# A change to a kernel

A Trainium2 kernel in raw Bass. Each change is traced through the code before it is run; then its result is given, and at the end why.

## The inputs

The reference program's inputs, by name, type and shape:

~~~text
x: float32 [256, 1024]
src: int32 [8192]
dst: int32 [8192]
L0_gnn_W_hh: float32 [2048, 1024]
L0_gnn_b_hh: float32 [1024]
L0_gnn_W_oo: float32 [2048, 1024]
L0_gnn_b_oo: float32 [1024]
L0_gnn_W_ho: float32 [2048, 1024]
L0_gnn_b_ho: float32 [1024]
L0_gnn_W_a: float32 [1024, 1]
L0_gnn_b_a: float32 [1]
L0_gnn_W_hn: float32 [2048, 1024]
L0_gnn_b_hn: float32 [1024]
L0_gnn_W_on: float32 [2048, 1024]
L0_gnn_b_on: float32 [1024]
L0_ffn_hasher_w: float32 [32, 1024]
L0_ffn_keys: float32 [256, 32]
L0_ffn_values_down: float32 [256, 1024, 32]
L0_ffn_values_up: float32 [256, 32, 1024]
L0_ffn_scale: float32 [1]
~~~

## The kernel

This version passes the check below. Parts that the changes do not touch are left out, as marked.

~~~python
from contextlib import ExitStack
import concourse.bass as bass
from concourse import mybir
from concourse.alu_op_type import AluOpType as ALU
F32 = mybir.dt.float32
F32R = mybir.dt.float32r
BF16 = mybir.dt.bfloat16
F16 = mybir.dt.float16
I32 = mybir.dt.int32
U32 = mybir.dt.uint32
ACT = mybir.ActivationFunctionType
RMAX = bass.bass_isa.ReduceOp.max
P = 128
N = 256
NT = N // P
D = 1024
C = D // P
HALF = 512
NH = 64
PADN = N + 2 * NH
PADZ = N + NH
E = 8192
ET = E // P
FIRST_TILE = [0, 1, 6, ET]
BATCH = 2 * P
NB = E // BATCH
XP = 256
PD = 32
TOPK = 4
GX = 16
NG = XP // GX
UNIT = 4096
WUNITS = 20
POOL_UNITS = [(0, 7), (1, 7), (0, 8)]
SLOT_W = WUNITS // 2
LAST = SLOT_W + NG
EPS = 1e-5
NEVER = -3.0e38
BLOCKS = GX * PD // P
def gnn_ffn(nc, x, src, dst, W_hh, b_hh, W_oo, b_oo, W_ho, b_ho, W_a, b_a, W_hn, b_hn, W_on, b_on,
            hasher_w, keys, values_down, values_up, scale, out):
    ctx = ExitStack()
    with ctx:
        def sb(name, shape, dt=F32, where=ctx):
            return where.enter_context(nc.sbuf_tensor(name, shape, dt))
        def sem(name):
            return ctx.enter_context(nc.semaphore(name))
# ... lines 48 to 50 left out
        xt = sb("xt", [P, NT, D])
        nf = sb("nf", [P, NT, D])
        nT_hi = sb("nT_hi", [P, C, PADN], F32R)
        nT_lo = sb("nT_lo", [P, C, PADN], F32R)
        iota = sb("iota", [P, N])
        node = sb("node", [P, 2])
        ident = sb("ident", [P, P])
        ones = sb("ones", [P, P])
        sel = sb("sel", [5, 5, P])
        bias = sb("bias", [5, D])
        segmax = sb("segmax", [P, N])
        segall = sb("segall", [P, N])
        logit = sb("logit", [P, ET])
# ... lines 64 to 68 left out
        idx_col = sb("idx_col", [P, 2, ET])
        hashT = sb("hashT", [P, C, PD])
        keysT = sb("keysT", [PD, XP])
# ... lines 72 to 74 left out
        mv = sb("mv", [P, NT, 2])
        ln = sb("ln", [P, 6, NT])
        with ExitStack() as early:
            idx_rows = sb("idx_rows", [ET, 2, P], I32, early)
            idx_rowf = sb("idx_rowf", [ET, 2, P], F32, early)
            hash_w = sb("hash_w", [PD, D], F32, early)
            keys_n = sb("keys_n", [P, NT, PD], F32, early)
        with ExitStack() as edge:
            tab_hi = sb("tab_hi", [P, 4, D], F32R, edge)
            tab_lo = sb("tab_lo", [P, 4, D], F32R, edge)
            onehot = sb("onehot", [P, 2, 4, BATCH], F32R, edge)
            idx_b = sb("idx_b", [P, 2, 2, BATCH], I32, edge)
            wa_b = sb("wa_b", [P, D], F32, edge)
            junk = sb("junk", [P, D], BF16, edge)
            pen = sb("pen", [P, N], F32, edge)
        with ExitStack() as late:
            zT_hi = sb("zT_hi", [P, C, PADZ], F32R, late)
            zT_lo = sb("zT_lo", [P, C, PADZ], F32R, late)
            junk2 = sb("junk2", [P, 2, N], F32, late)
            iota16 = sb("iota16", [P, N], F16, late)
            oh_src = sb("oh_src", [P, 2, N], F16, late)
            oh_dst = sb("oh_dst", [P, 2, 2, N], F16, late)
# ... lines 97 to 108 left out
        gw = sb("gw", [P, NT, GX * PD])
        gT_hi = sb("gT_hi", [P, BLOCKS, N], F32R)
        gT_lo = sb("gT_lo", [P, BLOCKS, N], F32R)
        ps = ctx.enter_context(nc.psum_tensor("ps", [P, 8 * HALF], F32))
        def bank(b, n=1):
            return ps[:, b * HALF:(b + n) * HALF]
        turned_cn = [bank(4 + 2 * t, 2).rearrange("p (c n) -> p c n", c=C) for t in range(NT)]
        high_cn = bank(4, 4).rearrange("p (c n) -> p c n", c=C)
        x_loaded = [sem(f"x_loaded{t}") for t in range(NT)]
        idx_loaded = sem("idx_loaded")
        small_loaded = sem("small_loaded")
        edge_loaded = sem("edge_loaded")
        batch_loaded = [sem(f"batch_loaded{s}") for s in range(2)]
        loaded = [sem(f"loaded{s}") for s in range(2)]
        hi_ready = [sem(f"hi_ready{s}") for s in range(2)]
        lo_ready = [sem(f"lo_ready{s}") for s in range(2)]
        used = [sem(f"used{s}") for s in range(2)]
        consts = sem("consts")
        pool_chain = sem("pool_chain")
        chain = sem("chain")
        var_ready = sem("var_ready")
        root_ready = sem("root_ready")
        norm_ready = sem("norm_ready")
        turned = sem("turned")
        turned_hi = sem("turned_hi")
        turned_lo = sem("turned_lo")
        idx_float = sem("idx_float")
        smallT = sem("smallT")
        small_ready = sem("small_ready")
        table_done = sem("table_done")
        tabhi_ready = sem("tabhi_ready")
        tablo_ready = sem("tablo_ready")
        onehot_ready = sem("onehot_ready")
        gathered = sem("gathered")
        pen_ready = sem("pen_ready")
        dot_done = sem("dot_done")
# ... lines 145 to 167 left out
        gThi_ready = sem("gThi_ready")
        gTlo_ready = sem("gTlo_ready")
        summed = sem("summed")
        out_ready = sem("out_ready")
        stored = sem("stored")
        def pair_of(i):
            return i % 4 if i < FIRST_TILE[2] else (i - FIRST_TILE[2]) % 4
        def rows(w, half, quarter):
            v = w[half * D:(half + 1) * D, :].rearrange("(p c) n -> p c n", c=C)
            return v[:, 4 * quarter:4 * quarter + 4, :]
        unit_source = [rows(w, h, q) for w in (W_hh, W_oo, W_ho) for h in range(2) for q in range(2)]
        unit_source += [rows(w, h, q) for h in range(2) for w in (W_hn, W_on) for q in range(2)]
        down_v = values_down.rearrange("n (p c) w -> p n (c w)", c=C)
        up_v = values_up.rearrange("n w d -> (n w) d").rearrange("(b q) d -> q b d", q=P)
        raw_down = raw[:, 0, :].rearrange("p (n k) -> p n k", n=GX)
        raw_up = [raw[:, s, :].rearrange("p (b d) -> p b d", b=BLOCKS) for s in range(2)]
        def half(t, s, j, down=False):
            if down:
                return t[:, s, :].rearrange("p (n k) -> p n k", n=GX)[:, :, j * 4 * PD:(j + 1) * 4 * PD]
            return t[:, s, j * UNIT // 2:(j + 1) * UNIT // 2]
        def tokens(t3, c, t):
            return t3[:, c, NH:NH + P] if t == 0 else t3[:, c, 4 * NH:PADN]
        def token_columns(k, t):
            if t == 1:
                return ((4 * NH, 0, P),)
            return ((NH, NH, NH), (2 * NH, 0, NH)) if k == 0 else ((2 * NH, 0, P),)
        block = ctx.enter_context(nc.Block())
        @block.sync
        def _(sp):
            x_v = x.rearrange("(t p) n -> p t n", p=P)
            for t in range(NT):
                sp.dma_start(xt[:, t, :], x_v[:, t, :]).then_inc(x_loaded[t], 16)
            for u in range(WUNITS):
                s, n = u % 2, u // 2
                if n:
                    sp.wait_ge(lo_ready[s], 2 * n)
                dst_ap = raw[:, s, :].rearrange("p (c n) -> p c n", c=4)
                sp.dma_start(dst_ap, unit_source[u]).then_inc(loaded[s], 16)
            sp.wait_ge(lo_ready[0], 2 * SLOT_W)
            sp.dma_start(raw_down, down_v[:, 0:GX, :]).then_inc(loaded[0], 16)
            with sp.Fori(0, NG - 1) as g:
                sp.wait_ge(lo_ready[0], 2 * g + 2 * (SLOT_W + 1))
                sp.dma_start(raw_down, down_v[:, bass.ds((g + 1) * GX, GX), :]).then_inc(loaded[0], 16)
                sp.wait_ge(lo_ready[1], 2 * g + 2 * SLOT_W)
                sp.dma_start(raw_up[1], up_v[:, bass.ds(g * BLOCKS, BLOCKS), :]).then_inc(loaded[1], 16)
            sp.wait_ge(lo_ready[0], 2 * LAST)
            sp.dma_start(raw_up[0], up_v[:, (NG - 1) * BLOCKS:NG * BLOCKS, :]).then_inc(loaded[0], 16)
            out_v = out.rearrange("(t p) n -> p t n", p=P)
            for t in range(NT):
                sp.wait_ge(out_ready, t + 1)
                sp.dma_start(out_v[:, t, :], xt[:, t, :]).then_inc(stored, 16)
            sp.wait_ge(stored, 16 * NT)
        @block.gpsimd
        def _(pool):
            made = [0]
            def constant(ins):
                made[0] += 1
                ins.then_inc(consts, 1)
                pool.wait_ge(consts, made[0])
            nc.gpsimd.memset(ident[:], 0.0).then_inc(pool_chain, 1)
            nc.gpsimd.memset(sel[:], 1.0).then_inc(pool_chain, 1)
            pool.wait_ge(pool_chain, 2)
            constant(nc.gpsimd.affine_select(out=ident[:], in_=ident[:], compare_op=ALU.not_equal, fill=1.0,
                                             base=0, pattern=[[-1, P]], channel_multiplier=1))
            constant(nc.gpsimd.affine_select(out=sel[:], in_=sel[:], compare_op=ALU.is_equal, fill=0.0,
                                             base=0, pattern=[[-1, 5], [0, P]], channel_multiplier=1))
            for T in (nT_hi, nT_lo):
                for at in (0, 3 * NH):
                    constant(nc.gpsimd.memset(T[:, :, at:at + NH].bitcast(F32), 0.0))
            for col, part, base in ((0, 0, NH), (0, NH, 0), (1, 0, P), (1, NH, P + NH)):
                constant(nc.gpsimd.iota(node[part:part + NH, col:col + 1], pattern=[[0, 1]], base=base,
                                        channel_multiplier=1, allow_small_or_imprecise_dtypes=True))
            constant(nc.gpsimd.iota(iota[:], pattern=[[1, N]], base=0, channel_multiplier=0,
                                    allow_small_or_imprecise_dtypes=True))
            constant(nc.gpsimd.memset(ones[:], 1.0))
            constant(nc.gpsimd.memset(segmax[:], NEVER))
            def load_batch(b, s):
                pool.dma_start(idx_b[:, s, 0, :], src[bass.ds(b * BATCH, BATCH)].partition_broadcast(P))\
                    .then_inc(batch_loaded[s], 16)
                pool.dma_start(idx_b[:, s, 1, :], dst[bass.ds(b * BATCH, BATCH)].partition_broadcast(P))\
                    .then_inc(batch_loaded[s], 16)
            load_batch(0, 0)
            load_batch(1, 1)
            with pool.Fori(1, NB // 2) as i:
                for s in range(2):
                    pool.wait_ge(onehot_ready, 2 * i - 1 + s)
                    load_batch(2 * i + s, s)
            pool.wait_ge(seg_done, ET)
            nc.gpsimd.partition_all_reduce(segall[:], segmax[:], P, RMAX).then_inc(segall_ready, 1)
            pool.wait_ge(gathered, ET)
            nc.gpsimd.memset(zT_hi[:, :, NH:2 * NH].bitcast(F32), 0.0).then_inc(pool_chain, 1)
            nc.gpsimd.memset(zT_lo[:, :, NH:2 * NH].bitcast(F32), 0.0).then_inc(pool_chain, 1)
            nc.gpsimd.tensor_copy(iota16[:], iota[:]).then_inc(pool_chain, 1)
            for s, n in POOL_UNITS:
                for j in range(2):
                    pool.wait_ge(hi_ready[s], 2 * n + j + 1)
                    nc.gpsimd.tensor_tensor(half(wlo, s, j), half(raw, s, j), half(whi, s, j).bitcast(F32),
                                            ALU.subtract).then_inc(lo_ready[s], 1)
        @block.scalar
        def _(act):
            act.dma_start(idx_rows[:, 0, :], src.rearrange("(t p) -> t p", p=P)).then_inc(idx_loaded, 16)
            act.dma_start(idx_rows[:, 1, :], dst.rearrange("(t p) -> t p", p=P)).then_inc(idx_loaded, 16)
            act.dma_start(hash_w[:], hasher_w).then_inc(small_loaded, 16)
            act.dma_start(keys_n[:], keys.rearrange("(t p) w -> p t w", p=P)).then_inc(small_loaded, 16)
            for q, b in enumerate((b_hh, b_oo, b_ho, b_hn, b_on)):
                act.dma_start(bias[q:q + 1, :], b.rearrange("(a n) -> a n", a=1)).then_inc(small_loaded, 16)
            act.dma_start(scale_b[:], scale.partition_broadcast(P)).then_inc(small_loaded, 16)
            act.dma_start(wa_b[:], W_a.rearrange("n a -> (n a)").partition_broadcast(P)).then_inc(edge_loaded, 16)
            act.dma_start(ba_b[:], b_a.partition_broadcast(P)).then_inc(edge_loaded, 16)
            def root(k):
                act.wait_ge(var_ready, k + 1)
                nc.scalar.activation(ln[:, 1, :], ln[:, 0, :], ACT.Sqrt).then_inc(root_ready, 1)
            def turn_hi(k):
                for t in range(NT):
                    act.wait_ge(turned, NT * k + t + 1)
                    for to, at, w in token_columns(k, t):
                        last = nc.scalar.activation(nT_hi[:, :, to:to + w], turned_cn[t][:, :, at:at + w], ACT.Copy)
                    last.then_inc(turned_hi, 1)
            def hi(s, n, first=False, down=False, other=False):
                act.wait_ge(loaded[s], 16 * n + 16)
                for j in range(2):
                    if not first:
                        act.wait_ge(used[s], 2 * n + (0 if other else j - 1))
                    nc.scalar.activation(half(whi, s, j, down), half(raw, s, j, down), ACT.Copy)\
                        .then_inc(hi_ready[s], 1)
            root(0)
            hi(0, 0, first=True)
            turn_hi(0)
            def table_hi(k, h):
                for t in range(NT):
                    if t == 0:
                        act.wait_ge(table_done, 2 * k + h + 1)
                    else:
                        act.wait_ge(used[1], 4 * k + 2 * h + 2)
                    if k:
                        act.wait_ge(gathered, FIRST_TILE[k])
                    nc.scalar.activation(tab_hi[:, 2 * h + t, :], bank(4 * h + 2 * t, 2), ACT.Copy)\
                        .then_inc(tabhi_ready, 1)
            for k in range(3):
                hi(1, 2 * k, first=k == 0)
                hi(0, 2 * k + 1)
                table_hi(k, 0)
                hi(1, 2 * k + 1)
                hi(0, 2 * k + 2)
                table_hi(k, 1)
            hi(1, 6)
            hi(0, 7)
            hi(1, 7)
            act.wait_ge(diff_ready, 1)
            nc.scalar.activation(ex[:], peak[:], ACT.Exp).then_inc(ex_ready, 1)
            act.wait_ge(ex_ready, 1)
            nc.scalar.activation(ex_16[:], ex[:], ACT.Copy).then_inc(ex_ready, 1)
            hi(0, 8)
            hi(1, 8)
            act.wait_ge(paired, ET)
            nc.scalar.activation(pT[:], bank(4, 2).rearrange("p (t n) -> p t n", t=NT)[:, :, 0:N], ACT.Copy)\
                .then_inc(pT_ready, 1)
            act.wait_ge(z_ready, 1)
            nc.scalar.activation(zT_hi[:, :, 0:NH], high_cn[:, :, 0:NH], ACT.Copy)
            nc.scalar.activation(zT_hi[:, :, 2 * NH:PADZ], high_cn[:, :, NH:N], ACT.Copy).then_inc(zhi_ready, 1)
            hi(0, 9)
            hi(1, 9)
            hi(0, SLOT_W, down=True, other=True)
            root(1)
            turn_hi(1)
            act.wait_ge(top_ready, 1)
            for t in range(NT):
                nc.scalar.activation(tope[:, t, 0:TOPK], tope[:, t, TOPK:2 * TOPK], ACT.Exp,
# ... lines 336 to 338 left out
            def silu(g):
                act.wait_ge(used[0], 2 * g + 2 * (SLOT_W + 1))
                nc.scalar.activation(act_g[:].rearrange("p t n -> p (t n)"), d_cols, ACT.Silu)\
                    .then_inc(silu_ready, 1)
            def gT_hi_part(g):
                act.wait_ge(gT_done, g + 1)
                nc.scalar.activation(gT_hi[:].rearrange("p b n -> p (b n)"), t_cols, ACT.Copy)\
                    .then_inc(gThi_ready, 1)
# ... lines 347 to 359 left out
        def _(dve):
            links = [0]
            def link(ins):
                links[0] += 1
                ins.then_inc(chain, 1)
                dve.wait_ge(chain, links[0])
            def lo(s, n, down=False):
                for j in range(2):
                    dve.wait_ge(hi_ready[s], 2 * n + (j + 1))
                    nc.vector.tensor_tensor(half(wlo, s, j, down), half(raw, s, j, down),
                                            half(whi, s, j, down).bitcast(F32), ALU.subtract)\
                        .then_inc(lo_ready[s], 1)
            def layer_norm(k):
                for t in range(NT):
                    if k == 0:
                        dve.wait_ge(x_loaded[t], 16)
                    for j in range(2):
                        last = nc.vector.bn_stats(stats[:, t, j, :], xt[:, t, j * HALF:(j + 1) * HALF])
                link(last)
                for t in range(NT):
                    last = nc.vector.bn_aggr(mv[:, t, :], stats[:, t, :, :].rearrange("p j s -> p (j s)"))
                link(last)
                nc.vector.tensor_scalar(ln[:, 0, :], mv[:, :, 1], EPS, None, ALU.add).then_inc(var_ready, 1)
                dve.wait_ge(root_ready, k + 1)
                link(nc.vector.reciprocal(ln[:, 2, :], ln[:, 1, :]))
                link(nc.vector.tensor_tensor(ln[:, 3, :], ln[:, 0, :], ln[:, 2, :], ALU.mult))
                link(nc.vector.tensor_tensor(ln[:, 4, :], ln[:, 3, :], ln[:, 1, :], ALU.add))
                link(nc.vector.tensor_scalar(ln[:, 3, :], ln[:, 4, :], 0.5, None, ALU.mult))
                link(nc.vector.reciprocal(ln[:, 5, :], ln[:, 3, :]))
                for t in range(NT):
                    nc.vector.tensor_scalar(nf[:, t, :], xt[:, t, :], mv[:, t, 0:1], ln[:, 5, t:t + 1],
                                            ALU.subtract, ALU.mult).then_inc(norm_ready, 1)
            def turn_lo(k):
                for t in range(NT):
                    dve.wait_ge(turned_hi, NT * k + t + 1)
                    for to, at, w in token_columns(k, t):
                        last = nc.vector.tensor_tensor(nT_lo[:, :, to:to + w], turned_cn[t][:, :, at:at + w],
                                                       nT_hi[:, :, to:to + w].bitcast(F32), ALU.subtract)
                    last.then_inc(turned_lo, 1)
            layer_norm(0)
            dve.wait_ge(idx_loaded, 32)
            nc.vector.tensor_copy(idx_rowf[:], idx_rows[:]).then_inc(idx_float, 1)
            turn_lo(0)
            lo(0, 0)
            dve.wait_ge(smallT, 1)
            nc.vector.tensor_copy(hashT[:].rearrange("p c w -> p (c w)"), bank(1)[:, 0:C * PD])
            nc.vector.tensor_copy(idx_col[:].rearrange("p a t -> p (a t)"), bank(0)[:, 0:2 * ET])
            nc.vector.tensor_copy(keysT[:], bank(2)[0:PD, 0:XP]).then_inc(small_ready, 1)
            def table_lo(k, h):
                for t in range(NT):
                    dve.wait_ge(tabhi_ready, 4 * k + 2 * h + t + 1)
                    nc.vector.tensor_tensor(tab_lo[:, 2 * h + t, :], bank(4 * h + 2 * t, 2),
                                            tab_hi[:, 2 * h + t, :].bitcast(F32), ALU.subtract)\
                        .then_inc(tablo_ready, 1)
            def make_onehot(b, s, free=True):
                dve.wait_ge(batch_loaded[s], 32 * (b // 2 + 1))
                if free:
                    dve.wait_ge(gathered, 2 * b - 2)
                for a in range(2):
                    for j in range(2):
                        last = nc.vector.tensor_scalar(onehot[:, s, 2 * a + j, :], idx_b[:, s, a, :],
                                                       node[:, j:j + 1], None, ALU.is_equal)
                last.then_inc(onehot_ready, 1)
            def edge_tile(i, q):
                dve.wait_ge(gathered, i + 1)
                nc.vector.scalar_tensor_tensor(out=junk[:], in0=bank(2 * q, 2), scalar=0.0, in1=wa_b[:],
                                               op0=ALU.max, op1=ALU.mult,
                                               accum_out=logit[:, bass.ds(i, 1)]).then_inc(dot_done, 1)
                if not isinstance(i, int) or i:
                    dve.wait_ge(seg_done, i)
                nc.vector.tensor_scalar(pen[:], iota[:], idx_col[:, 1, bass.ds(i, 1)], NEVER,
                                        ALU.not_equal, ALU.mult).then_inc(pen_ready, 1)
                dve.wait_ge(pen_ready, i + 1)
                dve.wait_ge(dot_done, i + 1)
                nc.vector.scalar_tensor_tensor(out=segmax[:], in0=pen[:], scalar=logit[:, bass.ds(i, 1)],
                                               in1=segmax[:], op0=ALU.add, op1=ALU.max).then_inc(seg_done, 1)
            dve.wait_ge(consts, 13)
            make_onehot(0, 0, free=False)
            make_onehot(1, 1, free=False)
            dve.wait_ge(small_ready, 1)
            dve.wait_ge(edge_loaded, 32)
            for k in range(3):
                lo(1, 2 * k)
                lo(0, 2 * k + 1)
                table_lo(k, 0)
                lo(1, 2 * k + 1)
                lo(0, 2 * k + 2)
                table_lo(k, 1)
# ... lines 448 to 451 left out
            lo(1, 6)
            def loop_onehot(it, s):
                dve.wait_ge(batch_loaded[s], 32 * it + 128)
                dve.wait_ge(gathered, 4 * it + 2 * s + 10)
                for a in range(2):
                    for j in range(2):
                        last = nc.vector.tensor_scalar(onehot[:, s, 2 * a + j, :], idx_b[:, s, a, :],
                                                       node[:, j:j + 1], None, ALU.is_equal)
                last.then_inc(onehot_ready, 1)
            LOOPS = ET // 4 - 2
# ... lines 462 to 469 left out
            def edge_peak(i, s):
                nc.vector.scalar_tensor_tensor(out=junk2[:, s, :], in0=iota[:], scalar=idx_col[:, 1, bass.ds(i, 1)],
                                               in1=segall[:], op0=ALU.is_equal, op1=ALU.mult,
                                               accum_out=peak[:, bass.ds(i, 1)]).then_inc(peak_done, 1)
            for s in range(2):
                edge_peak(s, s)
            with dve.Fori(1, ET // 2) as i:
                for s in range(2):
                    dve.wait_ge(peak_done, 2 * i - 1 + s)
                    edge_peak(2 * i + s, s)
            dve.wait_ge(peak_done, ET)
            link(nc.vector.tensor_scalar(peak[:], peak[:], ba_b[:, 0:1], None, ALU.add))
            link(nc.vector.tensor_scalar(logit[:], logit[:], ba_b[:, 0:1], None, ALU.add))
            nc.vector.tensor_tensor(peak[:], logit[:], peak[:], ALU.subtract).then_inc(diff_ready, 1)
            dve.wait_ge(ex_ready, 2)
            link(nc.vector.tensor_copy(ex_hi[:], ex_16[:]))
            link(nc.vector.tensor_tensor(ex_lo[:], ex[:], ex_hi[:], ALU.subtract))
            dve.wait_ge(pool_chain, 5)
            def onehot_rows(i, s):
                nc.vector.tensor_scalar(oh_src[:, s, :], iota16[:], idx_col[:, 0, bass.ds(i, 1)], None, ALU.is_equal)
                for part, e in enumerate((ex_hi, ex_lo)):
                    last = nc.vector.tensor_scalar(oh_dst[:, s, part, :], iota16[:], idx_col[:, 1, bass.ds(i, 1)],
                                                   e[:, bass.ds(i, 1)], ALU.is_equal, ALU.mult)
                last.then_inc(oh_ready, 1)
# ... lines 494 to 526 left out
            dve.wait_ge(hT_done, 1)
            nc.vector.tensor_copy(hT_sb[:], bank(1)[0:PD, 0:N]).then_inc(hT_copied, 1)
            dve.wait_ge(sim_done, 1)
            link(nc.vector.tensor_copy(sim[:], bank(2).rearrange("p (t n) -> p t n", t=NT)))
# ... lines 531 to 550 left out
            def weigh(g):
                dve.wait_ge(silu_ready, g + 1)
                for t in range(NT):
                    w = route[:, t, bass.ds(g * GX, GX)].unsqueeze(2).to_broadcast([P, GX, PD])
                    last = nc.vector.tensor_tensor(gw[:, t, :].rearrange("p (n w) -> p n w", n=GX),
                                                   act_g[:, t, :].rearrange("p (n w) -> p n w", n=GX), w, ALU.mult)
                last.then_inc(gw_ready, 1)
            def gT_lo_part(g):
                dve.wait_ge(gThi_ready, g + 1)
                nc.vector.tensor_tensor(gT_lo[:].rearrange("p b n -> p (b n)"), bank(6, 2),
                                        gT_hi[:].rearrange("p b n -> p (b n)").bitcast(F32), ALU.subtract)\
                    .then_inc(gTlo_ready, 1)
# ... lines 563 to 574 left out
            for t in range(NT):
                dve.wait_ge(summed, t + 1)
                nc.vector.scalar_tensor_tensor(out=xt[:, t, :], in0=bank(2 * t, 2), scalar=scale_b[:, 0:1],
                                               in1=xt[:, t, :], op0=ALU.mult, op1=ALU.add).then_inc(out_ready, 1)
        @block.tensor
        def _(pe):
            def transpose(o, i):
                k = i.shape[0]
                return nc.tensor.transpose(o, i, ident[0:k, 0:k])
            def turn(k):
                for t in range(NT):
                    pe.wait_ge(norm_ready, k * NT + t + 1)
                    for c in range(C):
                        last = transpose(turned_cn[t][:, c, :],
                                         nf[:, t, :].rearrange("p (q c) -> p c q", c=C)[:, c, :])
                    last.then_inc(turned, 1)
            pe.wait_ge(consts, 13)
            turn(0)
            pe.wait_ge(idx_float, 1)
            pe.wait_ge(small_loaded, 16 * 8)
            for a in range(2):
                transpose(bank(0)[:, a * ET:(a + 1) * ET], idx_rowf[:, a, :])
            for c in range(C):
                transpose(bank(1)[:, c * PD:(c + 1) * PD], hash_w[:].rearrange("w (q c) -> w c q", c=C)[:, c, :])
            for t in range(NT):
                last = transpose(bank(2)[0:PD, t * P:(t + 1) * P], keys_n[:, t, :])
            last.then_inc(smallT, 1)
            pe.wait_ge(turned_lo, NT)
            pe.wait_ge(small_ready, 1)
            def three(o, a_hi, a_lo, b_hi, b_lo, start, stop):
                nc.tensor.matmul(o, a_hi, b_hi, start=start, stop=False)
                nc.tensor.matmul(o, a_lo, b_hi, start=False, stop=False)
                return nc.tensor.matmul(o, a_hi, b_lo, start=False, stop=stop)
            w_hi = [whi[:, s, :].rearrange("p (c n) -> p c n", c=4) for s in range(2)]
            w_lo = [wlo[:, s, :].rearrange("p (c n) -> p c n", c=4) for s in range(2)]
            def gather(q, s, odd, first=None):
                for c in range(4):
                    if first is not None:
                        pe.wait_ge(tablo_ready, 4 * first + c + 1)
                    for h in range(2):
                        for part, tab in enumerate((tab_hi, tab_lo)):
                            last = nc.tensor.matmul(bank(2 * q + h), onehot[:, s, c, odd * P:(odd + 1) * P],
                                                    tab[:, c, h * HALF:(h + 1) * HALF],
                                                    start=c == 0 and part == 0, stop=c == 3 and part == 1)
                last.then_inc(gathered, 1)
            def project(k, h):
                if h == 1:
                    for t in range(NT):
                        for g in range(2):
                            nc.tensor.matmul(bank(4 + 2 * t + g), sel[:, k, :], bias[:, g * HALF:(g + 1) * HALF],
                                             start=True, stop=False)
                for s in range(2):
                    for cc in range(4):
                        if cc % 2 == 0:
                            pe.wait_ge(lo_ready[s], 2 * (2 * k + h) + cc // 2 + 1)
                        c = 4 * s + cc
                        for t in range(NT):
                            for g in range(2):
                                last = three(bank(4 * h + 2 * t + g), tokens(nT_hi, c, t), tokens(nT_lo, c, t),
                                             w_hi[s][:, cc, g * HALF:(g + 1) * HALF],
                                             w_lo[s][:, cc, g * HALF:(g + 1) * HALF],
                                             start=h == 0 and c == 0, stop=c == C - 1)
                            if c == C - 1 and t == 0:
                                last.then_inc(table_done, 1)
                        if cc % 2 == 1:
                            last.then_inc(used[s], 1)
            for k in range(3):
                if k:
                    pe.wait_ge(dot_done, FIRST_TILE[k])
                project(k, 0)
                project(k, 1)
                for i in range(FIRST_TILE[k], min(FIRST_TILE[k + 1], 8)):
                    pe.wait_ge(onehot_ready, i // 2 + 1)
                    if i >= 4:
                        pe.wait_ge(dot_done, i - 3)
                    gather(pair_of(i), (i // 2) % 2, i % 2, first=k if i == FIRST_TILE[k] else None)
            with pe.Fori(0, ET // 4 - 2) as it:
                for j in range(4):
                    pe.wait_ge(onehot_ready, 2 * it + 5 + j // 2)
                    pe.wait_ge(dot_done, 4 * it + 5 + j)
                    gather(pair_of(8 + j), j // 2, j % 2)
            pe.wait_ge(dot_done, ET)
            sel_cols = sel[:].rearrange("q b n -> q (b n)")
            for t, first in enumerate((3 * P + NH, 4 * P)):
                for half in range(2):
                    nc.tensor.matmul(bank(2 * t + half), sel_cols[:, first:first + P],
                                     bias[:, half * HALF:(half + 1) * HALF], start=True, stop=False)
            def new_nodes(aT_hi, aT_lo, columns, u, first_kind, stop=False):
                s = u % 2
                for cc in range(4):
                    if cc % 2 == 0:
                        pe.wait_ge(lo_ready[s], 2 * (u // 2) + cc // 2 + 1)
                    c = 4 * s + cc
                    for t in range(1 if first_kind else NT):
# ... lines 669 to 674 left out
                    if cc % 2 == 1:
                        last.then_inc(used[s], 1)
            own = (2 * NH, 0, 4 * NH)
            messages = (0, NH, 3 * NH)
# ... lines 679 to 681 left out
            new_nodes(nT_hi, nT_lo, own, 15, False)
            def pair(i, s, start=False, stop=False):
                pe.wait_ge(oh_ready, i + 1)
                for t in range(NT):
                    for part in range(2):
                        last = nc.tensor.matmul(bank(4 + t)[:, 0:N], oh_src[:, s, t * P:(t + 1) * P],
                                                oh_dst[:, s, part, :], start=start and part == 0,
                                                stop=stop and part == 1)
                last.then_inc(paired, 1)
# ... lines 691 to 727 left out
            def down(g):
                for c in range(C):
                    if c % 4 == 0:
                        pe.wait_ge(lo_ready[0], 2 * g + (2 * SLOT_W + c // 4 + 1))
                    for t in range(NT):
                        cols = slice((2 + 2 * t) * NH, (4 + 2 * t) * NH)
                        last = three(bank(4 + t), nT_hi[:, c, cols], nT_lo[:, c, cols],
                                     down_hi[:, c, :, :], down_lo[:, c, :, :], start=c == 0, stop=c == C - 1)
                    if c % 4 == 3:
                        last.then_inc(used[0], 1)
            def turn_group(g):
                pe.wait_ge(gw_ready, g + 1)
                for b in range(BLOCKS):
                    for t in range(NT):
                        last = transpose(ps[:, 6 * HALF + b * N + t * P:6 * HALF + b * N + (t + 1) * P],
                                         gw[:, t, b * P:(b + 1) * P])
                last.then_inc(gT_done, 1)
            def up_block(s, b, t, stop=False):
                for h in range(2):
                    last = three(bank(2 * t + h), gT_hi[:, b, t * P:(t + 1) * P], gT_lo[:, b, t * P:(t + 1) * P],
                                 w_hi[s][:, b, h * HALF:(h + 1) * HALF], w_lo[s][:, b, h * HALF:(h + 1) * HALF],
                                 start=False, stop=stop)
                return last
            def up(g):
                pe.wait_ge(gTlo_ready, g + 1)
                for b in range(BLOCKS):
                    if b % 2 == 0:
                        pe.wait_ge(lo_ready[1], 2 * g + (2 * SLOT_W + b // 2 + 1))
                    for t in range(NT):
                        last = up_block(1, b, t)
                    if b % 2 == 1:
                        last.then_inc(used[1], 1)
# ... lines 760 to 774 left out
_INS = ['x', 'src', 'dst', 'L0_gnn_W_hh', 'L0_gnn_b_hh', 'L0_gnn_W_oo', 'L0_gnn_b_oo', 'L0_gnn_W_ho', 'L0_gnn_b_ho',
        'L0_gnn_W_a', 'L0_gnn_b_a', 'L0_gnn_W_hn', 'L0_gnn_b_hn', 'L0_gnn_W_on', 'L0_gnn_b_on', 'L0_ffn_hasher_w',
        'L0_ffn_keys', 'L0_ffn_values_down', 'L0_ffn_values_up', 'L0_ffn_scale']
def kernel(**inputs):
# ... lines 779 to 784 left out
    for name in _INS:
        a = _np.ascontiguousarray(inputs[name])
        arrays[f"in_{name}_dram"] = a
        args.append(nc.dram_tensor(f"in_{name}_dram", a.shape, _mybir.dt.from_np(a.dtype), kind="ExternalInput").ap())
    out = nc.dram_tensor("out_0_dram", (N, D), _mybir.dt.float32, kind="ExternalOutput").ap()
# ... lines 790 to 793 left out
~~~

## The check

Each version is built for the chip and then run in the instruction-level simulator with its race detector on. The run must end, and the outputs must be finite and agree with the reference within bounds. A version can fail by a data race, a semaphore race, a deadlock, NaN or inf, wrong values, a read of memory that it has not written, or a refusal by the build. The simulator fills memory that was never written with NaN and refuses most reads of bytes that still belong to an earlier tile.

## Change 1, to the kernel above

~~~diff
--- before.py
+++ after.py
@@ -24,6 +24,8 @@
 FIRST_TILE = [0, 1, 6, ET]
 BATCH = 2 * P
 NB = E // BATCH
+GROUP = 4
+EG = ET // GROUP
 XP = 256
 PD = 32
 TOPK = 4
@@ -54,6 +56,7 @@
         nT_lo = sb("nT_lo", [P, C, PADN], F32R)
         iota = sb("iota", [P, N])
         node = sb("node", [P, 2])
+        row_no = sb("row_no", [P, 1])
         ident = sb("ident", [P, P])
         ones = sb("ones", [P, P])
         sel = sb("sel", [5, 5, P])
@@ -78,7 +81,9 @@
             idx_rows = sb("idx_rows", [ET, 2, P], I32, early)
             idx_rowf = sb("idx_rowf", [ET, 2, P], F32, early)
             hash_w = sb("hash_w", [PD, D], F32, early)
+            group_ends = sb("group_ends", [EG, 5], F32, early)
             keys_n = sb("keys_n", [P, NT, PD], F32, early)
+        halves = sb("halves", [1, EG], I32)
         with ExitStack() as edge:
             tab_hi = sb("tab_hi", [P, 4, D], F32R, edge)
             tab_lo = sb("tab_lo", [P, 4, D], F32R, edge)
@@ -87,6 +92,9 @@
             wa_b = sb("wa_b", [P, D], F32, edge)
             junk = sb("junk", [P, D], BF16, edge)
             pen = sb("pen", [P, N], F32, edge)
+        group_rows = junk[0:EG, :].bitcast(I32)
+        feat_hi = tab_hi[:, 2:4, :].rearrange("p a (c e) -> p (a c) e", e=P)
+        feat_lo = tab_lo[:, 2:4, :].rearrange("p a (c e) -> p (a c) e", e=P)
         with ExitStack() as late:
             zT_hi = sb("zT_hi", [P, C, PADZ], F32R, late)
             zT_lo = sb("zT_lo", [P, C, PADZ], F32R, late)
@@ -112,7 +120,8 @@
         ps = ctx.enter_context(nc.psum_tensor("ps", [P, 8 * HALF], F32))
         def bank(b, n=1):
             return ps[:, b * HALF:(b + n) * HALF]
-        turned_cn = [bank(4 + 2 * t, 2).rearrange("p (c n) -> p c n", c=C) for t in range(NT)]
+        turned_cn = [[bank(4 * k + 2 * t, 2).rearrange("p (c n) -> p c n", c=C) for t in range(NT)]
+                     for k in range(2)]
         high_cn = bank(4, 4).rearrange("p (c n) -> p c n", c=C)
         x_loaded = [sem(f"x_loaded{t}") for t in range(NT)]
         idx_loaded = sem("idx_loaded")
@@ -132,7 +141,12 @@
         turned = sem("turned")
         turned_hi = sem("turned_hi")
         turned_lo = sem("turned_lo")
+        picker_ready = sem("picker_ready")
+        feat_done = sem("feat_done")
+        feathi_ready = sem("feathi_ready")
+        featlo_ready = sem("featlo_ready")
         idx_float = sem("idx_float")
+        group_loaded = sem("group_loaded")
         smallT = sem("smallT")
         small_ready = sem("small_ready")
         table_done = sem("table_done")
@@ -171,7 +185,7 @@
         out_ready = sem("out_ready")
         stored = sem("stored")
         def pair_of(i):
-            return i % 4 if i < FIRST_TILE[2] else (i - FIRST_TILE[2]) % 4
+            return (i - FIRST_TILE[1 if i < FIRST_TILE[2] else 2]) % 4
         def rows(w, half, quarter):
             v = w[half * D:(half + 1) * D, :].rearrange("(p c) n -> p c n", c=C)
             return v[:, 4 * quarter:4 * quarter + 4, :]
@@ -219,6 +233,13 @@
             sp.wait_ge(stored, 16 * NT)
         @block.gpsimd
         def _(pool):
+            def load_batch(b, s):
+                pool.dma_start(idx_b[:, s, 0, :], src[bass.ds(b * BATCH, BATCH)].partition_broadcast(P))\
+                    .then_inc(batch_loaded[s], 16)
+                pool.dma_start(idx_b[:, s, 1, :], dst[bass.ds(b * BATCH, BATCH)].partition_broadcast(P))\
+                    .then_inc(batch_loaded[s], 16)
+            load_batch(0, 0)
+            load_batch(1, 1)
             made = [0]
             def constant(ins):
                 made[0] += 1
@@ -237,17 +258,12 @@
             for col, part, base in ((0, 0, NH), (0, NH, 0), (1, 0, P), (1, NH, P + NH)):
                 constant(nc.gpsimd.iota(node[part:part + NH, col:col + 1], pattern=[[0, 1]], base=base,
                                         channel_multiplier=1, allow_small_or_imprecise_dtypes=True))
+            constant(nc.gpsimd.iota(row_no[:], pattern=[[0, 1]], base=0, channel_multiplier=1,
+                                    allow_small_or_imprecise_dtypes=True))
             constant(nc.gpsimd.iota(iota[:], pattern=[[1, N]], base=0, channel_multiplier=0,
                                     allow_small_or_imprecise_dtypes=True))
             constant(nc.gpsimd.memset(ones[:], 1.0))
             constant(nc.gpsimd.memset(segmax[:], NEVER))
-            def load_batch(b, s):
-                pool.dma_start(idx_b[:, s, 0, :], src[bass.ds(b * BATCH, BATCH)].partition_broadcast(P))\
-                    .then_inc(batch_loaded[s], 16)
-                pool.dma_start(idx_b[:, s, 1, :], dst[bass.ds(b * BATCH, BATCH)].partition_broadcast(P))\
-                    .then_inc(batch_loaded[s], 16)
-            load_batch(0, 0)
-            load_batch(1, 1)
             with pool.Fori(1, NB // 2) as i:
                 for s in range(2):
                     pool.wait_ge(onehot_ready, 2 * i - 1 + s)
@@ -265,6 +281,7 @@
                                             ALU.subtract).then_inc(lo_ready[s], 1)
         @block.scalar
         def _(act):
+            act.dma_start(group_rows, dst.rearrange("(g n) -> g n", g=EG)).then_inc(group_loaded, 16)
             act.dma_start(idx_rows[:, 0, :], src.rearrange("(t p) -> t p", p=P)).then_inc(idx_loaded, 16)
             act.dma_start(idx_rows[:, 1, :], dst.rearrange("(t p) -> t p", p=P)).then_inc(idx_loaded, 16)
             act.dma_start(hash_w[:], hasher_w).then_inc(small_loaded, 16)
@@ -281,7 +298,7 @@
                 for t in range(NT):
                     act.wait_ge(turned, NT * k + t + 1)
                     for to, at, w in token_columns(k, t):
-                        last = nc.scalar.activation(nT_hi[:, :, to:to + w], turned_cn[t][:, :, at:at + w], ACT.Copy)
+                        last = nc.scalar.activation(nT_hi[:, :, to:to + w], turned_cn[k][t][:, :, at:at + w], ACT.Copy)
                     last.then_inc(turned_hi, 1)
             def hi(s, n, first=False, down=False, other=False):
                 act.wait_ge(loaded[s], 16 * n + 16)
@@ -292,19 +309,26 @@
                         .then_inc(hi_ready[s], 1)
             root(0)
             hi(0, 0, first=True)
+            for h in range(2):
+                act.wait_ge(feat_done, h + 1)
+                nc.scalar.activation(feat_hi[:, C * h:C * h + C, :].rearrange("p c e -> p (c e)"),
+                                     bank(4 + 2 * h, 2), ACT.Copy).then_inc(feathi_ready, 1)
+            hi(1, 0, first=True)
             turn_hi(0)
+            hi(0, 1)
+            hi(1, 1)
+            hi(0, 2)
             def table_hi(k, h):
                 for t in range(NT):
                     if t == 0:
-                        act.wait_ge(table_done, 2 * k + h + 1)
+                        act.wait_ge(table_done, 2 * (k - 1) + h + 1)
                     else:
                         act.wait_ge(used[1], 4 * k + 2 * h + 2)
-                    if k:
-                        act.wait_ge(gathered, FIRST_TILE[k])
+                    act.wait_ge(gathered, FIRST_TILE[k])
                     nc.scalar.activation(tab_hi[:, 2 * h + t, :], bank(4 * h + 2 * t, 2), ACT.Copy)\
                         .then_inc(tabhi_ready, 1)
-            for k in range(3):
-                hi(1, 2 * k, first=k == 0)
+            for k in (1, 2):
+                hi(1, 2 * k)
                 hi(0, 2 * k + 1)
                 table_hi(k, 0)
                 hi(1, 2 * k + 1)
@@ -393,21 +417,45 @@
                 for t in range(NT):
                     dve.wait_ge(turned_hi, NT * k + t + 1)
                     for to, at, w in token_columns(k, t):
-                        last = nc.vector.tensor_tensor(nT_lo[:, :, to:to + w], turned_cn[t][:, :, at:at + w],
+                        last = nc.vector.tensor_tensor(nT_lo[:, :, to:to + w], turned_cn[k][t][:, :, at:at + w],
                                                        nT_hi[:, :, to:to + w].bitcast(F32), ALU.subtract)
                     last.then_inc(turned_lo, 1)
             layer_norm(0)
+            dve.wait_ge(consts, 14)
+            dve.wait_ge(batch_loaded[0], 32)
+            for a in range(2):
+                for j, number in enumerate((row_no[:, 0:1], node[:, 1:2])):
+                    last = nc.vector.tensor_scalar(onehot[:, 1, 2 * a + j, 0:P], idx_b[:, 0, a, 0:P], number, None,
+                                                   ALU.is_equal)
+            last.then_inc(picker_ready, 1)
+            dve.wait_ge(group_loaded, 16)
+            nc.vector.tensor_reduce(group_ends[:, 0:1], group_rows, mybir.AxisListType.X, ALU.min)
+            link(nc.vector.tensor_reduce(group_ends[:, 1:2], group_rows, mybir.AxisListType.X, ALU.max))
+            nc.vector.tensor_scalar(group_ends[:, 2:3], group_ends[:, 0:1], float(P), None, ALU.is_lt)
+            link(nc.vector.tensor_scalar(group_ends[:, 3:4], group_ends[:, 1:2], float(P), 2.0, ALU.is_ge, ALU.mult))
+            nc.vector.tensor_tensor(group_ends[:, 4:5], group_ends[:, 2:3], group_ends[:, 3:4], ALU.add)
             dve.wait_ge(idx_loaded, 32)
             nc.vector.tensor_copy(idx_rowf[:], idx_rows[:]).then_inc(idx_float, 1)
+            lo(0, 0)
+            for h in range(2):
+                dve.wait_ge(feathi_ready, h + 1)
+                both = slice(C * h, C * h + C)
+                nc.vector.tensor_tensor(feat_lo[:, both, :].rearrange("p c e -> p (c e)"), bank(4 + 2 * h, 2),
+                                        feat_hi[:, both, :].rearrange("p c e -> p (c e)").bitcast(F32),
+                                        ALU.subtract).then_inc(featlo_ready, 1)
+            lo(1, 0)
             turn_lo(0)
-            lo(0, 0)
             dve.wait_ge(smallT, 1)
-            nc.vector.tensor_copy(hashT[:].rearrange("p c w -> p (c w)"), bank(1)[:, 0:C * PD])
-            nc.vector.tensor_copy(idx_col[:].rearrange("p a t -> p (a t)"), bank(0)[:, 0:2 * ET])
-            nc.vector.tensor_copy(keysT[:], bank(2)[0:PD, 0:XP]).then_inc(small_ready, 1)
+            nc.vector.tensor_copy(hashT[:].rearrange("p c w -> p (c w)"), bank(4)[:, 2 * ET:2 * ET + C * PD])
+            nc.vector.tensor_copy(idx_col[:].rearrange("p a t -> p (a t)"), bank(4)[:, 0:2 * ET])
+            nc.vector.tensor_copy(halves[:], bank(5)[0:1, XP:XP + EG])
+            nc.vector.tensor_copy(keysT[:], bank(5)[0:PD, 0:XP]).then_inc(small_ready, 1)
+            lo(0, 1)
+            lo(1, 1)
+            lo(0, 2)
             def table_lo(k, h):
                 for t in range(NT):
-                    dve.wait_ge(tabhi_ready, 4 * k + 2 * h + t + 1)
+                    dve.wait_ge(tabhi_ready, 4 * (k - 1) + 2 * h + t + 1)
                     nc.vector.tensor_tensor(tab_lo[:, 2 * h + t, :], bank(4 * h + 2 * t, 2),
                                             tab_hi[:, 2 * h + t, :].bitcast(F32), ALU.subtract)\
                         .then_inc(tablo_ready, 1)
@@ -433,12 +481,13 @@
                 dve.wait_ge(dot_done, i + 1)
                 nc.vector.scalar_tensor_tensor(out=segmax[:], in0=pen[:], scalar=logit[:, bass.ds(i, 1)],
                                                in1=segmax[:], op0=ALU.add, op1=ALU.max).then_inc(seg_done, 1)
-            dve.wait_ge(consts, 13)
             make_onehot(0, 0, free=False)
+            dve.wait_ge(feat_done, 2)
             make_onehot(1, 1, free=False)
             dve.wait_ge(small_ready, 1)
             dve.wait_ge(edge_loaded, 32)
-            for k in range(3):
+            edge_tile(0, pair_of(0))
+            for k in (1, 2):
                 lo(1, 2 * k)
                 lo(0, 2 * k + 1)
                 table_lo(k, 0)
@@ -585,37 +634,49 @@
                 for t in range(NT):
                     pe.wait_ge(norm_ready, k * NT + t + 1)
                     for c in range(C):
-                        last = transpose(turned_cn[t][:, c, :],
+                        last = transpose(turned_cn[k][t][:, c, :],
                                          nf[:, t, :].rearrange("p (q c) -> p c q", c=C)[:, c, :])
                     last.then_inc(turned, 1)
-            pe.wait_ge(consts, 13)
+            pe.wait_ge(consts, 14)
+            pe.wait_ge(norm_ready, NT)
+            pe.wait_ge(picker_ready, 1)
+            for h in range(2):
+                for c in range(C):
+                    for t in range(NT):
+                        last = nc.tensor.matmul(bank(4 + 2 * h, 2)[:, c * P:(c + 1) * P],
+                                                nf[:, t, :].rearrange("p (q c) -> p c q", c=C)[:, c, :],
+                                                onehot[:, 1, 2 * h + t, 0:P].bitcast(F32),
+                                                start=t == 0, stop=t == NT - 1)
+                last.then_inc(feat_done, 1)
             turn(0)
             pe.wait_ge(idx_float, 1)
             pe.wait_ge(small_loaded, 16 * 8)
+            pe.wait_ge(featlo_ready, 1)
             for a in range(2):
-                transpose(bank(0)[:, a * ET:(a + 1) * ET], idx_rowf[:, a, :])
+                transpose(bank(4)[:, a * ET:(a + 1) * ET], idx_rowf[:, a, :])
             for c in range(C):
-                transpose(bank(1)[:, c * PD:(c + 1) * PD], hash_w[:].rearrange("w (q c) -> w c q", c=C)[:, c, :])
-            for t in range(NT):
-                last = transpose(bank(2)[0:PD, t * P:(t + 1) * P], keys_n[:, t, :])
+                transpose(bank(4)[:, 2 * ET + c * PD:2 * ET + (c + 1) * PD],
+                          hash_w[:].rearrange("w (q c) -> w c q", c=C)[:, c, :])
+            transpose(bank(5)[0:1, XP:XP + EG], group_ends[:, 4:5])
+            for t in range(NT):
+                last = transpose(bank(5)[0:PD, t * P:(t + 1) * P], keys_n[:, t, :])
             last.then_inc(smallT, 1)
-            pe.wait_ge(turned_lo, NT)
-            pe.wait_ge(small_ready, 1)
             def three(o, a_hi, a_lo, b_hi, b_lo, start, stop):
                 nc.tensor.matmul(o, a_hi, b_hi, start=start, stop=False)
                 nc.tensor.matmul(o, a_lo, b_hi, start=False, stop=False)
                 return nc.tensor.matmul(o, a_hi, b_lo, start=False, stop=stop)
             w_hi = [whi[:, s, :].rearrange("p (c n) -> p c n", c=4) for s in range(2)]
             w_lo = [wlo[:, s, :].rearrange("p (c n) -> p c n", c=4) for s in range(2)]
-            def gather(q, s, odd, first=None):
-                for c in range(4):
+            def gather(q, s, odd, quarters=(0, 1, 2, 3), first=None):
+                for c in quarters:
                     if first is not None:
-                        pe.wait_ge(tablo_ready, 4 * first + c + 1)
+                        pe.wait_ge(tablo_ready, 4 * (first - 1) + c + 1)
                     for h in range(2):
                         for part, tab in enumerate((tab_hi, tab_lo)):
                             last = nc.tensor.matmul(bank(2 * q + h), onehot[:, s, c, odd * P:(odd + 1) * P],
                                                     tab[:, c, h * HALF:(h + 1) * HALF],
-                                                    start=c == 0 and part == 0, stop=c == 3 and part == 1)
+                                                    start=c == 0 and part == 0,
+                                                    stop=c == quarters[-1] and part == 1)
                 last.then_inc(gathered, 1)
             def project(k, h):
                 if h == 1:
@@ -638,21 +699,51 @@
                                 last.then_inc(table_done, 1)
                         if cc % 2 == 1:
                             last.then_inc(used[s], 1)
-            for k in range(3):
-                if k:
-                    pe.wait_ge(dot_done, FIRST_TILE[k])
+            pe.wait_ge(featlo_ready, 2)
+            for h in range(2):
+                for s in range(2):
+                    for cc in range(4):
+                        if cc % 2 == 0:
+                            pe.wait_ge(lo_ready[s], 2 * h + cc // 2 + 1)
+                        c = 4 * s + cc
+                        for g in range(2):
+                            last = three(bank(6 + g), feat_hi[:, C * h + c, :], feat_lo[:, C * h + c, :],
+                                         w_hi[s][:, cc, g * HALF:(g + 1) * HALF],
+                                         w_lo[s][:, cc, g * HALF:(g + 1) * HALF],
+                                         start=h == 0 and c == 0, stop=False)
+                        if cc % 2 == 1:
+                            last.then_inc(used[s], 1)
+            for g in range(2):
+                last = nc.tensor.matmul(bank(6 + g), sel[:, 0, :], bias[:, g * HALF:(g + 1) * HALF],
+                                        start=False, stop=True)
+            last.then_inc(gathered, 1)
+            pe.wait_ge(turned_lo, NT)
+            pe.wait_ge(small_ready, 1)
+            for k in (1, 2):
+                if k == 2:
+                    pe.wait_ge(dot_done, FIRST_TILE[2])
                 project(k, 0)
+                if k == 1:
+                    pe.wait_ge(dot_done, 1)
                 project(k, 1)
-                for i in range(FIRST_TILE[k], min(FIRST_TILE[k + 1], 8)):
+                for i in range(FIRST_TILE[k], min(FIRST_TILE[k + 1], 2 * GROUP)):
                     pe.wait_ge(onehot_ready, i // 2 + 1)
                     if i >= 4:
                         pe.wait_ge(dot_done, i - 3)
                     gather(pair_of(i), (i // 2) % 2, i % 2, first=k if i == FIRST_TILE[k] else None)
-            with pe.Fori(0, ET // 4 - 2) as it:
-                for j in range(4):
+            def gather_group(it, quarters):
+                for j in range(GROUP):
                     pe.wait_ge(onehot_ready, 2 * it + 5 + j // 2)
                     pe.wait_ge(dot_done, 4 * it + 5 + j)
-                    gather(pair_of(8 + j), j // 2, j % 2)
+                    gather(pair_of(2 * GROUP + j), j // 2, j % 2, quarters)
+            with pe.Fori(0, EG - 2) as it:
+                which = pe.value_load(halves[0:1, bass.ds(it + 2, 1)], min_val=1, max_val=3)
+                with pe.If(which == 1):
+                    gather_group(it, (0, 1, 2))
+                with pe.If(which == 2):
+                    gather_group(it, (0, 1, 3))
+                with pe.If(which == 3):
+                    gather_group(it, (0, 1, 2, 3))
             pe.wait_ge(dot_done, ET)
             sel_cols = sel[:].rearrange("q b n -> q (b n)")
             for t, first in enumerate((3 * P + NH, 4 * P)):
~~~

### Trace

**Step 1. The hunks.**
- Constants: `GROUP = 4`, `EG = 64/4 = 16`.
- SBUF: `row_no` [128,1]; `group_ends` [16,5] in `early`; `halves` [1,16] I32 between `early` and `edge`. Views: `group_rows` on `junk`, `feat_hi`/`feat_lo` on rows 2:4 of `tab_hi`/`tab_lo`.
- `turned_cn[k][t]`: banks 0-3 for k=0, 4-7 for k=1.
- New semaphores `picker_ready`, `feat_done`, `feathi_ready`, `featlo_ready`, `group_loaded`.
- `pair_of`: tile 0 is pair 3, tiles 1..5 are 0,1,2,3,0.
- Pool: the two first batch loads move to the front; a 14th constant.
- ACT: a DMA of `dst` into `group_rows`; feature copies; table k=0 dropped.
- DVE: picker one-hots, group min/max, `feat_lo`, small copies from banks 4-5, `halves`, `edge_tile(0, pair_of(0))`.
- PE: feature matmuls, a direct projection of tile 0 into banks 6-7, k in (1, 2), and a loop with `value_load` and three `If`s.

**Step 2. Where do the new SBUF tensors lie?** `early` is closed before `halves` is made, so a stack allocator puts `halves` on the first 64 bytes of `idx_rows`. `edge` then starts 64 bytes later. Early holds 1024+1024+4096+20+256, about 6.4 KB, while `tab_hi[:, 0:2]` covers 64..8256. The feature views start at 8256, beyond every early tensor; `onehot`, `idx_b` and `junk` lie higher still. So the moved batch loads and the `group_rows` DMA touch no early bytes. `halves` is written on DVE after `smallT`, which follows PE's wait on `idx_float`, the completion of the only read of `idx_rows`; both index DMAs were awaited before that. Table row 0 falls on early bytes only after `project(1, 0)`, which follows the small transposes. No overlap is unordered. Growth is tens of bytes and the total cannot be formed, since allocations are left out.

**Step 3. The picker and feature matmuls.** `made` counts 2+4+4+1+1+1+1 = 14, equal to both `wait_ge(consts, 14)`. `row_no` is 0..127 and `node[:, 1:2]` is 128..255, matching the natural row order of `nf`; the rotated column `node[:, 0:1]` is correctly avoided. DVE waits `batch_loaded[0]` at 32, both DMAs of slot 0. PE waits `norm_ready` 2 and `picker_ready` 1. For h=0, c=0..7, the output columns c*128 fill banks 4 and 5; h=1 fills 6 and 7. Each c is a complete start/stop pair before the next opens in that bank, so a cleared bit loses no open sum. `make_onehot(1, 1)` overwrites slot 1 only after `feat_done` 2. That closes the reuse.

**Step 4. Are banks 4-5 reused too early by the small transposes?** PE waits `featlo_ready` 1. That increment is DVE's read of banks 4-5, itself behind ACT's read through `feathi_ready` 1. Columns: 128+256 = 384 in bank 4 and 256+16 = 272 in bank 5. `group_ends[:, 4:5]` is [16,1], its output [1,16], its identity 16x16. Its writer precedes the DVE copy that raises `idx_float`, and VectorE's queue is strict FIFO by the Trainium skill's PSUM page. That page's point needed here is that the semaphore update fires at completion.

The RAW pairs among `group_ends` have `link` between them: columns 0/1, then 2/3, then the sum. The skill's VectorE warning that a same-engine read after write needs a wait is met there.

**Step 5. Projection of tile 0.** It waits `featlo_ready` 2, so banks 6-7 have been read. h=0,s=0 needs `lo_ready[0]` 1,2; s=1 needs `lo_ready[1]` 1,2; h=1 needs 3,4 on each. Start is set only for h=0,c=0, and the bias closes with `start=False, stop=True`. `gathered` becomes 1. `edge_tile(0, 3)` reads `bank(6, 2)`, which agrees. `project(1, 1)`, which rewrites banks 4-7, waits `dot_done` 1; `small_ready` covers banks 4-5 and `turned_lo` 2 covers banks 0-3.

**Step 6. Can the engines wait in a circle?** ACT: `hi(0,0)`, features, `hi(1,0)`, `turn_hi(0)`, `hi(0,1)` on `used[0]` 1,2, `hi(1,1)` on `used[1]` 1,2, `hi(0,2)` on `used[0]` 3,4. DVE: `lo(0,0)`, features, `lo(1,0)`, `turn_lo(0)`, `smallT`, `lo(0,1)`, `lo(1,1)`, `lo(0,2)`. PE: features, `turn(0)`, small transposes, projection. PE reaches `smallT` needing `featlo_ready` 1, which DVE raises before waiting on it. The projection's h=0 frees units for `hi(0,1)` and `hi(1,1)`; its h=1 s=0 frees `hi(0,2)`. `edge_tile(0)` then finds `gathered` 1. `hi(0,3)` waits `used[0]` 5,6 from `project(1, 0)`, whose inputs `lo(0,2)` and `lo(1,2)` lie ahead of it. No circle.

**Step 7. Table counts.** k=1,h=0: `table_done` 1, `used[1]` 6 = 4 from the projection + 2. k=2,h=1: `table_done` 4, `used[1]` 12 = 4+8. `tabhi_ready` and `tablo_ready` run 4*(k-1)+..., with four increments per k. Rows 2:4, holding the features, are overwritten after `gathered` 1, the end of the projection. Consistent.

**Step 8. Gathers.** Tile 1 writes banks 0-1 after `tablo_ready` 1, the read of those banks; its last quarter waits 4, so tiles 2.. meet finished tables. Tile 4 on pair 3 waits `dot_done` 1 (tile 0); tile 5 on pair 0 waits 2 (tile 1). Tiles 6,7 use pairs 0,1. In the loop, it=0,j=0 is tile 8, pair 2; `dot_done` 5 covers tile 3, the last earlier tile on that pair. it=7,j=1 is tile 37, waiting 34, after tile 33. it=13,j=3 is tile 63, waiting 60, after tile 59. The DVE loop lines and lines 448-451 are left out; `pair_of` is unchanged for tiles 6 and up.

**Step 9. The skipped quarters.** Value = (min<128) + 2*(max>=128), always 1..3. Quarter 2 is dst below 128, quarter 3 above, so a skipped quarter's one-hots are all zero. `halves[it+2]` covers tiles 8+4*it..11+4*it, index at most 15. Stop falls on `quarters[-1]`. Exactly one branch runs, so `gathered` still rises once per tile. PE has waited `small_ready`, raised after the `halves` copy on the same queue. No unwritten entry is read.

**Step 10. Legality of new operands.** `group_rows` is 1024 bf16 = 512 I32, matching 8192/16. The reduction runs along the free axis. The F32 bitcast of `onehot` pairs with F32 `nf`; the feature products use F32R on both sides. All outputs fit one bank per instruction. The argument order of `tensor_reduce` and the `value_load`/`If` forms cannot be settled from printed lines; the Trainium skill does not say.

**Step 11. Weighing.** No fault was found. The riskiest new access is the overwrite of banks 4-5 by the small transposes, closed by `pe.wait_ge(featlo_ready, 1)`; next is the `halves` read, closed by `pe.wait_ge(small_ready, 1)`. The residual risk is a builder rule on the new calls. The forecast is a pass.

Verdict before the run: it passes the check (chance of passing: 80 in 100).

### Result

The version passed the check.

## Why change 1 passed

A near version failed with a data race:

~~~text
RaceCondition: Single-core race (core 0)
WRITE(tab_hi) without proper synchronization with prior op READ(idx_rows) which is DVE instruction #24, but this WRITE is only synchronized with DVE instructions through #18.
Prior Instruction I-494 : DVE TensorCopy wait:S[idx_loaded]>=32 out=[dt.float32@idx_rowf_set:[[256, 64], [1, 256]]] in=[dt.int32@idx_rows_set:[[256, 64], [1, 256]]]  update:S[idx_float]++1
Current Instruction I-237 : ACT Activation wait:S[feat_done]>=1 out=[dt.float32r@tab_hi_set:[[4096, 128], [1, 1024]]] in=[dt.float32@ps_set+2048:[[4096, 128], [1, 1024]], 0, 1, 0] func=ActivationFunctionType.Copy  update:S[feathi_ready]++1
~~~

From that version to this one:

~~~diff
--- before.py
+++ after.py
@@ -82,5 +82,4 @@
             idx_rowf = sb("idx_rowf", [ET, 2, P], F32, early)
             hash_w = sb("hash_w", [PD, D], F32, early)
-            group_rows = sb("group_rows", [EG, GROUP * P], I32, early)
             group_ends = sb("group_ends", [EG, 5], F32, early)
             keys_n = sb("keys_n", [P, NT, PD], F32, early)
@@ -94,6 +93,7 @@
             junk = sb("junk", [P, D], BF16, edge)
             pen = sb("pen", [P, N], F32, edge)
-        feat_hi = tab_hi[:, 0:2, :].rearrange("p a (c e) -> p (a c) e", e=P)
-        feat_lo = tab_lo[:, 0:2, :].rearrange("p a (c e) -> p (a c) e", e=P)
+        group_rows = junk[0:EG, :].bitcast(I32)
+        feat_hi = tab_hi[:, 2:4, :].rearrange("p a (c e) -> p (a c) e", e=P)
+        feat_lo = tab_lo[:, 2:4, :].rearrange("p a (c e) -> p (a c) e", e=P)
         with ExitStack() as late:
             zT_hi = sb("zT_hi", [P, C, PADZ], F32R, late)
@@ -282,5 +282,5 @@
         @block.scalar
         def _(act):
-            act.dma_start(group_rows[:], dst.rearrange("(g n) -> g n", g=EG)).then_inc(group_loaded, 16)
+            act.dma_start(group_rows, dst.rearrange("(g n) -> g n", g=EG)).then_inc(group_loaded, 16)
             act.dma_start(idx_rows[:, 0, :], src.rearrange("(t p) -> t p", p=P)).then_inc(idx_loaded, 16)
             act.dma_start(idx_rows[:, 1, :], dst.rearrange("(t p) -> t p", p=P)).then_inc(idx_loaded, 16)
@@ -430,6 +430,6 @@
             last.then_inc(picker_ready, 1)
             dve.wait_ge(group_loaded, 16)
-            nc.vector.tensor_reduce(group_ends[:, 0:1], group_rows[:], mybir.AxisListType.X, ALU.min)
-            link(nc.vector.tensor_reduce(group_ends[:, 1:2], group_rows[:], mybir.AxisListType.X, ALU.max))
+            nc.vector.tensor_reduce(group_ends[:, 0:1], group_rows, mybir.AxisListType.X, ALU.min)
+            link(nc.vector.tensor_reduce(group_ends[:, 1:2], group_rows, mybir.AxisListType.X, ALU.max))
             nc.vector.tensor_scalar(group_ends[:, 2:3], group_ends[:, 0:1], float(P), None, ALU.is_lt)
             link(nc.vector.tensor_scalar(group_ends[:, 3:4], group_ends[:, 1:2], float(P), 2.0, ALU.is_ge, ALU.mult))
~~~

The riskiest place is the reuse of early bytes by the feature views. `early` is closed before `edge` opens, and the near version's message confirms that `tab_hi` lies over `idx_rows`. There, `tab_hi[:, 0:2, :]` let ACT's first feature copy (I-237) write row 0 after only `feat_done`. That count follows `picker_ready`, which DVE raises before `nc.vector.tensor_copy(idx_rowf[:], idx_rows[:])` (I-494). The message says so: the read is DVE #24, and the write is synchronized only through #18.

The line that keeps this version right is `feat_hi = tab_hi[:, 2:4, :]`. By the printed shapes and stack order, row 2 starts 8192 bytes into `tab_hi`, at 8256 after the 64 bytes of `halves`, padding aside. The early tensors now total 1024+1024+4096+20+256 = 6420 bytes.

Moving `group_rows` to `junk` matters too: its 2048 bytes would make the total 8468, past 8256, so `keys_n` would likely overlap (not run). Rows 0 and 1 are first written by `table_hi(1, 0)`, after `table_done`, which follows `small_ready` and so every early read.

The rule, from the code and the message: reused bytes need the new writer ordered after the old reader.

On a chip. No chip run of this version is shown, and a pass in the simulator leaves that open.

The trace in hindsight. The forecast was right. Step 2 decided it: it recounted about 6.4 KB of early bytes against a feature start of 8256, and tied row 0's later write to `project(1, 0)`. The near run confirms the overlay that step assumed. Recounted and agreeing: 14 constants, `used[1]` 6 and 12, tile 37 waiting 34, tile 63 waiting 60, and `halves` index at most 15. Step 11 ranked the PSUM reuse of banks 4-5 above the SBUF overlay; both were closed by earlier steps. Step 10's open doubt about `tensor_reduce`, `value_load` and `If` is settled for the build and simulator by the pass. Step 8 left the unprinted DVE loop lines open.

To carry over. When a new early write goes into a buffer that overlays closed tensors, add up the old tensors' bytes and check that the write starts beyond them, or that its waits cover the old readers' and writers' completion.
